# A change to a kernel

A Trainium2 kernel in raw Bass. Each change is traced through the code before it is run; then its result is given, and at the end why.

## The inputs

From the reference program:

~~~python
kernel_name = 'mk_early_fusion_d1_tok_img256_r4_ac461f'
~~~

The reference program's inputs, by name, type and shape:

~~~text
x: float32 [4, 64, 128, 64]
txt: float32 [4, 512, 64]
L0_tok_W: float32 [64, 1152]
L0_attn_ln_gamma: float32 [64]
L0_attn_ln_beta: float32 [64]
L0_attn_Wq: float32 [64, 64]
L0_attn_bq: float32 [64]
L0_attn_Wk: float32 [64, 64]
L0_attn_bk: float32 [64]
L0_attn_Wv: float32 [64, 64]
L0_attn_bv: float32 [64]
L0_attn_Wpos: float32 [64, 64]
L0_attn_u_bias: float32 [4, 16]
L0_attn_v_bias: float32 [4, 16]
L0_attn_Wout: float32 [64, 64]
L0_attn_bout: float32 [64]
L0_ffn_Wq_pk: float32 [64, 512]
L0_ffn_pk_keys: float32 [2, 64, 8, 32]
L0_ffn_Wq: float32 [64, 512]
L0_ffn_keys_table: float32 [32768, 64]
L0_ffn_values_table: float32 [32768, 64]
L0_ffn_Wo: float32 [512, 64]
~~~

## The kernel

This version passes the check below. Parts that the changes do not touch are left out, as marked.

~~~python
from contextlib import ExitStack
import numpy as np
import concourse.bass as bass
from concourse import mybir
F32 = mybir.dt.float32
U32 = mybir.dt.uint32
I32 = mybir.dt.int32
ALU = mybir.AluOpType
ACT = mybir.ActivationFunctionType
AX = mybir.AxisListType
P = 128
B, C, T, V = 4, 64, 128, 64
PATCH, STRIDE = 16, 8
NPATCH = (T + STRIDE - PATCH) // STRIDE + 1
FREQ = PATCH // 2 + 1
D = 64
TXT = 512
S = V * NPATCH + TXT
NT = S // P
NTOK = V * NPATCH // P
H1, DH1 = 4, 16
H2, DH2 = 8, 64
NKEY, TOPK, DKEY = 64, 16, 32
NKV = NKEY * NKEY
EPS = 1e-5
LOWEST = -3.0e38
BANK = 512
SPANS = [(r0, TOPK // (r0 + 1)) for r0 in range(TOPK)]
NCAND = sum(n for _, n in SPANS)
RING = 4
def shape_constants():
# ... lines 32 to 38 left out
    rot = np.stack([np.concatenate([f, g], 0) / root for a in (lo, up)
                    for f, g in ((np.cos(a), np.cos(a)), (-np.sin(a), np.sin(a)))], 1).astype(np.float32)
    rot = np.ascontiguousarray(rot.reshape(D, 4, NT, P).transpose(2, 0, 1, 3))
# ... lines 42 to 48 left out
    iota = np.tile(np.arange(NCAND, dtype=np.float32), (P, 1))
    offs = np.tile(np.repeat(np.arange(H2, dtype=np.float32) * NKV, TOPK), (P, 1))
    p, f = np.arange(PATCH)[None, :], np.arange(FREQ)[:, None]
    t = 2 * np.pi * f * p / PATCH
    dft = (np.concatenate([np.cos(t), -np.sin(t)], 0) / np.sqrt(float(PATCH))).astype(np.float32)
    return {"c_pe": pe, "c_rot": rot, "c_upper": upper, "c_seam": seam, "c_future": future,
            "c_own": own.reshape(P, 3 * H1), "c_iota": iota, "c_offs": offs, "c_dft": dft,
            "c_ident": np.eye(P, dtype=np.float32)}
def steps(first=0, count=NT, after=True):
    order = []
    for t in range(first, first + count):
        a = [("rel", t + 1, h) for h in range(H1)] if after or t + 1 < NT else None
        p = after or t + 2 < NT
        e = [("pk", t - 1, h) for h in range(H2)] if t else []
        late = t > 0
        head = [("mix", t - 1, 6)] * late
        if a:
            order += head + [a[0]] + [("mix", t - 1, 7)] * late + e[0:1] + [("kT", t - 1, 3)] * late
            order += [a[1], ("mix", t, 0)] + e[1:2] + [a[2], ("mix", t, 1)] + e[2:3] + [a[3], ("kT", t, 0)] + e[3:4]
            order += [("project", t + 1), ("mix", t, 2)] + e[4:5] + [("norm", t + 1)]
        else:
            order += head + e[0:1] + [("mix", t - 1, 7), ("kT", t - 1, 3)] + e[1:2] + [("mix", t, 0)] + e[2:3]
            order += [("mix", t, 1), ("kT", t, 0)] + e[3:4] + [("mix", t, 2)] + e[4:5]
        order += [("q", t + 2)] * p + e[5:6]
        order += [("sim", t + 1), ("select", t + 1, 0)] * bool(a) + e[6:7] + [("mix", t, 3), ("kT", t, 1)]
        order += [("select", t + 1, 1)] * bool(a) + e[7:8] + [("rot", t + 2)] * p + [("select", t + 1, 2)] * bool(a)
        order += [("mix", t, 4)] + [("final", t - 1)] * late + [("select", t + 1, 3)] * bool(a)
        order += [("mix", t, 5), ("kT", t, 2)]
    t = NT - 1
    e = [("pk", t, h) for h in range(H2)]
    return order + [e[0], ("mix", t, 6), e[1], ("mix", t, 7), e[2], ("kT", t, 3)] + e[3:] + [("final", t)]
def opening():
    return ([("q", 0), ("rot", 0)] + [("rel", 0, h) for h in range(H1)] + [("project", 0), ("norm", 0), ("q", 1), ("sim", 0),
            ("select", 0, 0), ("select", 0, 1), ("rot", 1), ("select", 0, 2), ("select", 0, 3)])
def tiles_of(step):
    return NT if step[0] == "rel" else step[1] + 1
def numbered(order):
    uses = {"scores": {}, "unit": {}, "turned": {}, "misc": {}, "output": {}}
    total = dict.fromkeys(uses, 0)
    def take(what, key, n=1):
        uses[what][key] = total[what]
        total[what] += n
    for step in order:
        kind, t = step[:2]
        if kind in ("rel", "pk"):
            for what in ("scores", "unit", "output"):
                take(what, step)
            take("turned", step, -(-tiles_of(step) // 4))
        elif kind in ("rot", "sim"):
            take("scores", step)
        elif kind in ("q", "kT"):
            take("misc", step)
        elif kind == "project":
            take("misc", ("ctxT", t))
            take("output", step)
        elif kind == "norm":
            for name in ("xT", "qT", "pkT"):
                take("misc", (name, t))
        elif kind == "final":
            take("misc", ("oT", t))
            take("output", step)
    return uses, total
def next_scores(order, n):
    for i in range(n + 1, len(order)):
        kind, t = order[i][:2]
        if kind in ("rel", "pk", "rot", "sim"):
            source = {"rot": ("q", t), "sim": ("norm", t), "pk": ("kT", t, order[i][-1] // 2)}.get(kind)
            return order[i] if source not in order[n + 1:i] else None
    return None
def program(nc, a, out):
    OPENING, BATCH, LAST = opening(), steps(), steps(after=False)
# ... lines 120 to 123 left out
    def walk_batches(eng, walk):
        def parity(no):
            return lambda what, use: no[what][use] % 2
        walk(OPENING, 0, lambda what, use: opening_no[what][use], parity(opening_no))
        with eng.Fori(0, B - 1) as b:
            walk(BATCH, b, lambda what, use: b * batch_total[what] + (opening_total[what] + batch_no[what][use]),
                 parity(batch_no))
        walk(LAST, B - 1, lambda what, use: (B - 1) * batch_total[what] + opening_total[what] + last_no[what][use],
             parity(last_no))
    with ExitStack() as ctx:
        def sb(name, shape, dt=F32):
            return ctx.enter_context(nc.sbuf_tensor(name, shape, dt))
        def sem(name):
            return ctx.enter_context(nc.semaphore(name))
        ps = ctx.enter_context(nc.psum_tensor("ps", [P, 8 * BANK], F32))
        S_ps = ps[:, 0:4 * BANK]
# ... lines 140 to 142 left out
        M_ps = ps[:, 7 * BANK:8 * BANK]
        REL_OUT, PK_OUT = O_ps[:, 192:256], O_ps[:, 256:320]
        kfeat = sb("kfeat", [P, S])
        xt = [sb(f"xt{i}", [D, P + 1]) for i in range(2)]
        h0 = [sb(f"h0{i}", [P, D]) for i in range(2)]
        v1 = sb("v1", [P, NT, D])
        kT = sb("kT", [P, H2 // 2, S])
# ... lines 150 to 153 left out
        work = union[:, 8192:8192 + 4 * S]
        probs = [work[:, i * S:(i + 1) * S] for i in range(2)]
        probsT = [work[:, (2 + i) * S:(3 + i) * S] for i in range(2)]
        rot_prod = sb("rot_prod", [D, 4 * H1 * P])
        sim = sb("sim", [P, 2 * H2, NKEY])
        sim_rest = sb("sim_rest", [P, 2 * H2, NKEY])
        match = sb("match", [P, 4 * TOPK * NCAND])
        cand_rest = sb("cand_rest", [P, H2, NCAND])
        cand_i = sb("cand_i", [P, H2, NCAND])
        qfeat = union[:, 14336:15872]
        wq2 = sb("wq2", [D, P]); wk2 = sb("wk2", [D, P]); wv = sb("wv", [D, D]); wout = sb("wout", [D, D])
        wpos = sb("wpos", [D, 2, H1, D])
        bq2 = sb("bq2", [P, 1]); uv2 = sb("uv2", [P, 1]); bk2 = sb("bk2", [P, 1]); bquv = sb("bquv", [P, 1])
# ... lines 167 to 182 left out
        embT = kT[0:D, 3, 0:NTOK * P]
        stat = sb("stat", [P, 6, NT])
        tl_n = sb("tl_n", [P, 1, D]); tl_q = sb("tl_q", [P, 1, D])
        qq = sb("qq", [P, P + 1])
        rowmax = sb("rowmax", [P, 2]); rowsum = sb("rowsum", [P, 2]); rowinv = sb("rowinv", [P, 2])
        ctx1 = sb("ctx1", [P, D]); ctxT = sb("ctxT", [D, P]); x2T = sb("x2T", [D, P])
        h1 = [sb(f"h1{i}", [P, D]) for i in range(3)]
        q2T = [sb(f"q2T{i}", [P, 4, P]) for i in range(3)]
        pkT = union[:, 15872:16384].rearrange("p (a b) -> p a b", a=4)
        best = sb("best", [P, 16, TOPK]); best_i = sb("best_i", [P, 16, TOPK], U32)
        i1s = sb("i1s", [P, H2, TOPK])
        cand = sb("cand", [P, H2, NCAND])
        fin = sb("fin", [P, H2, TOPK]); fin_pos = sb("fin_pos", [P, H2, TOPK], U32)
        picked = sb("picked", [P, 4 * TOPK])
        fsum = sb("fsum", [P, H2])
        weight = [sb(f"weight{i}", [P, H2, TOPK]) for i in range(2)]
        index = [sb(f"index{i}", [P, H2 * TOPK], U32) for i in range(2)]
        k2 = sb("k2", [P, H2 // 2, 2 * DH2])
        ao = sb("ao", [P, H2 * DH2]); aoT = sb("aoT", [P, 4, P])
        outt = [sb(f"outt{i}", [P, D]) for i in range(2)]
# ... lines 203 to 210 left out
        scores_free = sem("scores_free")
# ... lines 212 to 219 left out
        output_free = sem("output_free")
# ... lines 221 to 227 left out
        xT_dram = nc.dram_tensor("xT_scratch", (D, B * S + 1), F32, kind="Internal").ap()
        h0_dram = nc.dram_tensor("h0_scratch", (B * S, D), F32, kind="Internal").ap()
        k_dram = nc.dram_tensor("k_scratch", (D, B * S), F32, kind="Internal").ap()
        v_dram = nc.dram_tensor("v_scratch", (B * S, D), F32, kind="Internal").ap()
        scratch = nc.dram_tensor("wtok_scratch", (PATCH, C, D), F32, kind="Internal").ap()
# ... lines 233 to 237 left out
        N_LOADS = 1 + len(small) + len(rowwise) + 1 + 1 + B + 4
        passed = sem("passed")
        def stand(eng):
            eng.sem_inc(passed, 1)
        block = ctx.enter_context(nc.Block())
        @block.sync
        def _(sp):
# ... lines 245 to 262 left out
            for half in range(2):
                sp.dma_start(wtok[half * C:(half + 1) * C, :, :],
                             scratch[half * 8:(half + 1) * 8].rearrange("p c d -> c p d")).then_inc(wtok_in, 16)
            with sp.Fori(0, B // 2) as i:
                for par in range(2):
# ... lines 268 to 276 left out
            sp.wait_ge(pad_stored, 16)
            def load_tile(b, t):
                i = t % 2
                if not (isinstance(b, int) and t < 2 and b == 0):
                    sp.wait_ge(feat_ready, b * NT + t + 1)
                    sp.wait_ge(h0_used, b * NT + t - 1)
                sp.dma_start(rot[i][:], a["c_rot"][t % NT]).then_inc(rot_in[i], 16)
                sp.dma_start(xt[i][:], xT_dram[:, bass.ds(b * S + t * P, P + 1)]).then_inc(xt_in[i], 16)
                sp.dma_start(h0[i][:], h0_dram[bass.ds(b * S + t * P, P), :]).then_inc(h0_in[i], 16)
            def load_batch(b):
                sp.dma_start(kfeat[D:P, :], k_dram[:, bass.ds(b * S, S)]).then_inc(kv_in, 16)
                sp.dma_start(v1[:], v_dram[bass.ds(b * S, S), :].rearrange("(t p) d -> p t d", p=P)).then_inc(kv_in, 16)
            def store_tile(b, t, at):
                sp.wait_ge(output_free, at("output", ("final", t)) + 2)
                sp.dma_start(out[bass.ds(b, 1), t * P:(t + 1) * P, :].rearrange("b p d -> (b p) d"),
                             outt[t % 2][:]).then_inc(out_done[t % 2], 16)
            def walk_sp(order, b, at, parity):
                if order is OPENING:
                    load_batch(0)
                    for t in range(3):
                        load_tile(0, t)
                    return
                for t in range(NT):
                    more = order is BATCH
                    if more or t + 3 < NT:
                        load_tile(b, t + 3)
                    if t == NT - 2 and more:
                        sp.wait_ge(pv_ready, at("unit", ("rel", NT - 1, H1 - 1)) + 3)
                        load_batch(b + 1)
                    if t:
                        store_tile(b, t - 1, at)
                store_tile(b, NT - 1, at)
            walk_batches(sp, walk_sp)
# ... lines 310 to 312 left out
        def _(pool):
            pool.wait_ge(consts_set, 1)
            pool.dma_start(xT_dram[:, B * S:B * S + 1], keys[0:D, 0, 200:201], allow_slow_non_contiguous=True).then_inc(pad_stored, 16)
            with pool.Fori(0, B) as b:
                pool.wait_ge(tok_kept, b + 2)
# ... lines 318 to 341 left out
        def _(pe):
            pe.wait_ge(weights_in, 16 * N_LOADS)
            for c in range(C * D // BANK):
                last = pe.matmul(ps[0:PATCH, c * BANK:(c + 1) * BANK], dft[:], w18[:, c * BANK:(c + 1) * BANK],
                                 start=True, stop=True)
            last.then_inc(w18_used, 1)
            pe.wait_ge(wtok_made, 1)
            pe.wait_ge(wtok_in, 32)
# ... lines 350 to 385 left out
            def walk_pe(order, b, at, parity):
                def misc_slot(use, ahead=0):
                    pe.wait_ge(misc_kept, at("misc", use) + 1 + ahead)
                def score_slot(step):
                    pe.wait_ge(scores_free, at("scores", step) + 1)
                def output_slot(step, ahead=0):
                    pe.wait_ge(output_free, at("output", step) + 1 + ahead)
                def fill_rot(step):
                    t = step[1]
                    misc_slot(("q", t), 1)
                    score_slot(step)
                    stand(pe)
                    for kind in range(2):
                        for v in range(2):
                            for h in range(H1):
                                c = (kind * 2 + v) * BANK + h * P
                                last = pe.matmul(S_ps[0:D, c:c + P], wpos[:, v, h, :], qq[0:D, kind:kind + P],
                                                 start=True, stop=True)
                    last.then_inc(scores_ready, 1)
                def fill_rel(step):
                    _, t, h = step
# ... lines 407 to 409 left out
                    if h == 0 and t == 0:
                        pe.wait_ge(kv_in, b * 32 + (32 if order is OPENING else 64))
                    score_slot(step)
                    seam_at = (t + 1) * P
# ... lines 414 to 424 left out
                    pe.matmul(X_ps[:, P:P + w], qfeat[:, q:q + P], kfeat[:, t * P:t * P + w],
                              start=True, stop=True).then_inc(scores_ready, 1)
                def fill_pk(step):
                    _, t, h = step
                    misc_slot(("kT", t, h // 2), 1)
                    score_slot(step)
                    p0 = (h % 2) * DH2
                    n = (t + 1) * P
                    for c in range(0, n, BANK):
                        e = min(n, c + BANK)
                        last = pe.matmul(S_ps[:, c:e], q2T[t % 3][p0:p0 + DH2, h // 2, :], kT[p0:p0 + DH2, h // 2, c:e],
                                         start=True, stop=True)
                    last.then_inc(scores_ready, 1)
                def fill_sim(step):
                    misc_slot(("pkT", step[1]), 1)
                    score_slot(step)
                    for q in range(4):
                        last = pe.matmul(S_ps[:, q * 4 * NKEY:(q + 1) * 4 * NKEY], pkT[:, q, :], keys[:, q, :],
                                         start=True, stop=True)
                    last.then_inc(scores_ready, 1)
                fill = {"rot": fill_rot, "rel": fill_rel, "pk": fill_pk, "sim": fill_sim}
                def turn(step):
                    tiles = tiles_of(step)
                    pe.wait_ge(scores_free, at("scores", step) + 2)
                    i = parity("unit", step)
                    for g in range(-(-tiles // 4)):
                        bank = T_ps[(parity("turned", step) + g) % 2]
                        pe.wait_ge(turned_kept, at("turned", step) + g + 1)
                        for j in range(4 * g, min(tiles, 4 * g + 4)):
                            last = pe.transpose(bank[:, (j % 4) * P:(j % 4 + 1) * P], probs[i][:, j * P:(j + 1) * P], ident[:])
                        last.then_inc(turned, 1)
                def weigh(step):
                    kind, t, h = step
                    tiles = tiles_of(step)
                    i = parity("unit", step)
                    output_slot(step)
                    for j in range(tiles):
                        if j % 4 == 0:
                            pe.wait_ge(turned_kept, at("turned", step) + j // 4 + 3)
                        if kind == "rel":
                            o, val = O_ps[:, h * DH1:(h + 1) * DH1], v1[:, j, h * DH1:(h + 1) * DH1]
                        else:
                            o, val = O_ps[:, D + i * DH2:D + (i + 1) * DH2], v2[:, j, h, :]
                        last = pe.matmul(o, probsT[i][:, j * P:(j + 1) * P], val, start=(j == 0), stop=(j == tiles - 1))
                    last.then_inc(pv_ready, 1)
                def queries(t):
                    pe.wait_ge(xt_in[t % 2], b * (NT // 2) * 16 + 16 * (t // 2) + 16)
                    misc_slot(("q", t))
                    pe.matmul(M_ps[:, 0:P + 1], wq2[:], xt[t % 2][:], start=True, stop=True).then_inc(misc_ready, 1)
                def project(t):
                    output_slot(("rel", t, H1 - 1), 1)
                    misc_slot(("ctxT", t))
                    stand(pe)
                    pe.transpose(M_ps[0:D, 0:P], ctx1[:], ident[:]).then_inc(misc_ready, 1)
                    misc_slot(("ctxT", t), 1)
                    output_slot(("project", t))
                    stand(pe)
                    pe.matmul(REL_OUT, ctxT[:], wout[:], start=True, stop=True).then_inc(rel_out, 1)
                def norm(t):
                    pe.wait_ge(x2_ready, b * NT + t + 1)
                    misc_slot(("xT", t))
                    stand(pe)
                    pe.transpose(M_ps[0:D, 0:P], tl_n[:, 0, :], ident[:]).then_inc(misc_ready, 1)
                    for use, w in ((("qT", t), wqf), (("pkT", t), wpk)):
                        misc_slot(use)
                        for q in range(4):
                            last = pe.matmul(M_ps[:, q * P:(q + 1) * P], w[:, q * P:(q + 1) * P], x2T[:],
                                             start=True, stop=True)
                        last.then_inc(misc_ready, 1)
                def turn_keys(t, pair):
                    pe.wait_ge(k2_ready, b * (NT * 4) + t * 4 + pair + 1)
                    misc_slot(("kT", t, pair))
                    pe.transpose(M_ps[:, 0:P], k2[:, pair, :], ident[:]).then_inc(misc_ready, 1)
                def final(t):
                    output_slot(("pk", t, H2 - 1), 1)
                    misc_slot(("oT", t))
                    for q in range(4):
                        last = pe.transpose(M_ps[:, q * P:(q + 1) * P], ao[:, q * P:(q + 1) * P], ident[:])
                    last.then_inc(misc_ready, 1)
                    misc_slot(("oT", t), 1)
                    output_slot(("final", t))
                    for q in range(4):
                        last = pe.matmul(PK_OUT, aoT[:, q, :], wo[:, q, :], start=(q == 0), stop=(q == 3))
                    last.then_inc(pk_out, 1)
                other = {"q": queries, "project": project, "norm": norm, "kT": turn_keys, "final": final}
                filled = None
                for n, step in enumerate(order):
                    if step[0] in fill:
                        if filled is None:
                            fill[step[0]](step)
                        if step[0] in ("rel", "pk"):
                            turn(step)
                        filled = next_scores(order, n)
                        if filled:
                            fill[filled[0]](filled)
                        if step[0] in ("rel", "pk"):
                            weigh(step)
                    elif step[0] in other:
                        other[step[0]](*step[1:])
            walk_batches(pe, walk_pe)
        @block.scalar
        def _(act):
            act.sem_inc(scores_free, 1)
# ... lines 528 to 554 left out
            def walk_act(order, b, at, parity):
                def copy_misc(use, dst, src, func=ACT.Copy, **kw):
                    act.wait_ge(misc_ready, at("misc", use) + 1)
                    act.activation(dst, src, func, **kw).then_inc(misc_kept, 1)
                def exps(step):
                    i, n = parity("unit", step), tiles_of(step) * P
                    act.wait_ge(max_ready, at("unit", step) + 1)
                    act.activation(probs[i][:, 0:n], S_ps[:, 0:n], ACT.Exp,
                                   bias=rowmax[:, i:i + 1], accum_out=rowsum[:, i:i + 1]).then_inc(scores_free, 1)
                def copy_turned(step):
                    i, tiles = parity("unit", step), tiles_of(step)
                    act.wait_ge(pv_ready, at("unit", step) + 1)
                    for g in range(-(-tiles // 4)):
                        bank = T_ps[(parity("turned", step) + g) % 2]
                        act.wait_ge(turned, at("turned", step) + g + 1)
                        w = min(tiles - 4 * g, 4) * P
                        act.activation(probsT[i][:, g * BANK:g * BANK + w], bank[:, 0:w], ACT.Copy).then_inc(turned_kept, 1)
                for step in order:
# ... lines 573 to 578 left out
                    elif kind == "project":
                        copy_misc(("ctxT", t), ctxT[:], M_ps[0:D, 0:P])
                        act.wait_ge(var_ready, b * NT + t + 1 + 2 * B)
                        act.activation(stat[:, 3, 0:1], stat[:, 2, 0:1], ACT.Sqrt).then_inc(dev_ready, 1)
                    elif kind == "norm":
                        copy_misc(("xT", t), x2T[:], M_ps[0:D, 0:P])
                        copy_misc(("qT", t), q2T[t % 3][:].rearrange("p a b -> p (a b)"), M_ps, scale=DH2 ** -0.5)
                        copy_misc(("pkT", t), pkT.rearrange("p a b -> p (a b)"), M_ps)
                    elif kind == "sim":
                        act.wait_ge(scores_ready, at("scores", step) + 1)
                        act.activation(sim[:].rearrange("p l k -> p (l k)"), S_ps[:, 0:1024], ACT.Copy).then_inc(scores_free, 1)
                    elif kind == "select" and step[2] == 2:
                        act.wait_ge(exp_asked, b * NT + t + 1)
# ... lines 592 to 598 left out
        def _(dve):
            def layer_norm(src, dst, sq, n, asked):
                mean, ssum, var, dev, inv, tmp = (stat[:, k, 0:n] for k in range(6))
                dve.tensor_reduce(ssum, src, AX.X, ALU.add)
                dve.drain()
                dve.tensor_scalar(mean, ssum, 1.0 / D, None, ALU.mult)
                dve.drain()
                dve.tensor_tensor(dst, src, mean.unsqueeze(2).broadcast_to([P, n, D]), ALU.subtract)
                dve.drain()
                dve.tensor_tensor(sq, dst, dst, ALU.mult)
                dve.drain()
                dve.tensor_reduce(ssum, sq, AX.X, ALU.add)
                dve.drain()
                dve.tensor_scalar(var, ssum, 1.0 / D, EPS, ALU.mult, ALU.add).then_inc(var_ready, 1)
                dve.wait_ge(dev_ready, asked)
                dve.reciprocal(inv, dev)
                dve.drain()
                dve.tensor_tensor(tmp, inv, inv, ALU.mult)
                dve.drain()
                dve.tensor_tensor(tmp, tmp, var, ALU.mult)
                dve.drain()
                dve.tensor_scalar(tmp, tmp, -0.5, 1.5, ALU.mult, ALU.add)
                dve.drain()
                dve.tensor_tensor(inv, inv, tmp, ALU.mult)
                dve.drain()
                dve.tensor_tensor(dst, dst, inv.unsqueeze(2).broadcast_to([P, n, D]), ALU.mult)
                dve.drain()
# ... lines 626 to 646 left out
            def walk_dve(order, b, at, parity):
# ... lines 648 to 662 left out
                def rel_max(t, h):
                    key = ("rel", t, h)
                    par = parity("unit", key)
                    dve.wait_ge(scores_ready, at("scores", key) + 1)
                    t = t % NT
                    stand(dve)
                    dve.copy_predicated(S_ps[:, t * P:(t + 1) * P], upper[:], X_ps[:, 0:P])
                    dve.drain()
                    w = P + 1 if t + 1 < NT else P
                    dve.copy_predicated(S_ps[:, t * P:t * P + w], seam[:, 0:w], X_ps[:, P:P + w])
                    dve.drain()
                    dve.tensor_reduce(rowmax[:, par:par + 1], S_ps[:, 0:S], AX.X, ALU.max, negate=True).then_inc(max_ready, 1)
                def pk_max(t, h):
                    key = ("pk", t, h)
                    par = parity("unit", key)
                    dve.wait_ge(scores_ready, at("scores", key) + 1)
                    dve.tensor_tensor(S_ps[:, t * P:(t + 1) * P], S_ps[:, t * P:(t + 1) * P], future[:], ALU.add)
                    dve.drain()
                    dve.tensor_reduce(rowmax[:, par:par + 1], S_ps[:, 0:(t + 1) * P], AX.X, ALU.max,
                                      negate=True).then_inc(max_ready, 1)
                def normalise(key):
                    kind, t, h = key
                    par = parity("unit", key)
                    dve.wait_ge(pv_ready, at("unit", key) + 3)
                    dve.reciprocal(rowinv[:, par:par + 1], rowsum[:, par:par + 1])
                    dve.drain()
                    if kind == "rel":
                        ins = dve.tensor_scalar(ctx1[:, h * DH1:(h + 1) * DH1], O_ps[:, h * DH1:(h + 1) * DH1],
                                                rowinv[:, par:par + 1], None, ALU.mult)
                    else:
                        ins = dve.tensor_scalar(ao[:, h * DH2:(h + 1) * DH2], O_ps[:, D + par * DH2:D + (par + 1) * DH2],
                                                rowinv[:, par:par + 1], None, ALU.mult)
                    ins.then_inc(output_free, 1)
                def mix_rows(t, h):
                    n = t * H2 + h
                    g = rows[n % RING]
                    dve.wait_ge(gathered[n % RING], b * (NT * H2 // RING * TOPK * 16) + (n // RING + 1) * TOPK * 16)
                    dve.tensor_tensor(g, g, weight[t % 2][:, h, :].unsqueeze(2).broadcast_to([P, TOPK, 2 * DH2]), ALU.mult)
                    dve.drain()
                    gd = g.rearrange("p s d -> p d s")
                    dve.tensor_reduce(k2[:, h // 2, (h % 2) * DH2:(h % 2 + 1) * DH2], gd[:, 0:DH2, :], AX.X, ALU.add)
                    ins = dve.tensor_reduce(v2[:, t, h, :], gd[:, DH2:2 * DH2, :], AX.X, ALU.add).then_inc(rows_free, 1)
                    if h % 2:
                        dve.drain().then_inc(k2_ready, 1)
                def after_attention(t):
                    dve.wait_ge(rel_out, b * NT + t + 1)
                    dve.tensor_tensor(tl_q[:, 0, :], REL_OUT, bout[:], ALU.add).then_inc(output_free, 1)
                    dve.drain()
                    dve.wait_ge(h0_in[t % 2], b * (NT // 2) * 16 + 16 * (t // 2) + 16)
                    dve.tensor_tensor(h1[t % 3][:], tl_q[:, 0, :], h0[t % 2][:], ALU.add).then_inc(h0_used, 1)
                    dve.drain()
                    layer_norm(h1[t % 3][:].unsqueeze(1), tl_n[:], tl_q[:], 1, b * NT + t + 1 + 2 * B)
                    dve.drain().then_inc(x2_ready, 1)
                def select(t, part):
                    if part == 0:
                        dve.wait_ge(scores_free, at("scores", ("sim", t)) + 2)
                        stand(dve)
                        for l in range(2 * H2):
                            dve.max(best[:, l, 0:8], sim[:, l, :])
                        dve.drain()
                        for l in range(2 * H2):
                            dve.match_replace(sim_rest[:, l, :], best[:, l, 0:8], sim[:, l, :], LOWEST)
                            dve.max_index(best_i[:, l, 0:8], best[:, l, 0:8], sim[:, l, :])
                        dve.drain()
                    elif part == 1:
# ... lines 728 to 731 left out
                            dve.max_index(best_i[:, l, 8:16], best[:, l, 8:16], sim_rest[:, l, :])
                        dve.drain()
                        dve.scalar_tensor_tensor(out=i1s[:].rearrange("p h r -> p (h r)"),
                                                 in0=best_i[:, H2:2 * H2, :].rearrange("p h r -> p (h r)"), scalar=float(NKEY),
                                                 in1=offs[:], op0=ALU.mult, op1=ALU.add)
                        dve.drain()
                        for c, first, second in ((cand, best[:, 0:H2, :], best[:, H2:2 * H2, :]),
                                                 (cand_i, best_i[:, 0:H2, :], i1s[:])):
                            done = 0
                            for r0, n in SPANS:
                                if n == 1:
                                    break
                                dve.tensor_tensor(c[:, :, done:done + n], second[:, :, 0:n],
                                                  first[:, :, r0:r0 + 1].broadcast_to([P, H2, n]), ALU.add)
                                done += n
                            dve.tensor_tensor(c[:, :, done:NCAND], first[:, :, r0:TOPK],
                                              second[:, :, 0:1].broadcast_to([P, H2, TOPK - r0]), ALU.add)
                        dve.drain()
                    elif part == 2:
                        for h in range(H2):
                            dve.max(fin[:, h, 0:8], cand[:, h, :])
                        dve.drain()
                        for h in range(H2):
                            dve.match_replace(cand_rest[:, h, :], fin[:, h, 0:8], cand[:, h, :], LOWEST)
                            dve.max_index(fin_pos[:, h, 0:8], fin[:, h, 0:8], cand[:, h, :])
                        dve.drain()
                        for h in range(H2):
                            dve.max(fin[:, h, 8:16], cand_rest[:, h, :])
                        dve.drain()
                        for h in range(H2):
                            dve.max_index(fin_pos[:, h, 8:16], fin[:, h, 8:16], cand_rest[:, h, :])
                        dve.tensor_copy(fsum[:], fin[:, :, 0])
                        dve.drain()
                        dve.tensor_tensor(fin[:], fin[:], fsum[:].unsqueeze(2).broadcast_to([P, H2, TOPK]),
                                          ALU.subtract).then_inc(exp_asked, 1)
                    if part < 2:
                        return
                    half = part - 2
                    hs = slice(4 * half, 4 * half + 4)
                    m = match[:].rearrange("p (j c) -> p j c", c=NCAND)
                    dve.tensor_tensor(m, iota[:].unsqueeze(1).broadcast_to([P, 4 * TOPK, NCAND]),
                                      fin_pos[:, hs, :].rearrange("p h k -> p (h k)").unsqueeze(2)
                                      .broadcast_to([P, 4 * TOPK, NCAND]), ALU.is_equal)
                    dve.drain()
                    m4 = match[:].rearrange("p (h k c) -> p h k c", h=4, k=TOPK)
                    dve.tensor_tensor(m4, m4, cand_i[:, hs, :].unsqueeze(2).broadcast_to([P, 4, TOPK, NCAND]), ALU.mult)
                    dve.drain()
                    dve.tensor_reduce(picked[:], m, AX.X, ALU.add)
                    dve.drain()
                    ins = dve.tensor_copy(index[t % 2][:, half * 4 * TOPK:(half + 1) * 4 * TOPK], picked[:])
                    if part == 2:
                        return
                    ins.then_inc(index_ready, 1)
                    dve.wait_ge(exp_made, b * NT + t + 1)
                    dve.tensor_reduce(fsum[:], fin[:], AX.X, ALU.add)
                    dve.drain()
                    dve.reciprocal(fsum[:], fsum[:])
                    dve.drain()
                    dve.tensor_tensor(weight[t % 2][:], fin[:], fsum[:].unsqueeze(2).broadcast_to([P, H2, TOPK]), ALU.mult)
                    dve.drain()
                def final(t):
                    dve.wait_ge(pk_out, b * NT + t + 1)
                    dve.wait_ge(out_done[t % 2], b * (NT // 2) * 16 + 16 * (t // 2) + 16)
                    dve.tensor_tensor(outt[t % 2][:], PK_OUT, h1[t % 3][:], ALU.add).then_inc(output_free, 1)
                other = {"rot": features, "project": after_attention, "mix": mix_rows, "select": select, "final": final}
                unit = None
                for step in order:
                    if step[0] in ("rel", "pk"):
                        (rel_max if step[0] == "rel" else pk_max)(*step[1:])
                        if unit:
                            normalise(unit)
                        unit = step
                    elif step[0] in other:
                        if unit and step[0] in ("project", "final"):
                            normalise(unit)
                            unit = None
                        other[step[0]](*step[1:])
                        if unit and step[0] in ("mix", "select"):
                            normalise(unit)
                            unit = None
                if unit:
                    normalise(unit)
            walk_batches(dve, walk_dve)
def kernel(**inputs):
    import concourse.bacc as bacc
    from concourse.bass_utils import run_bass_kernel_spmd
    i = {k: np.asarray(v) for k, v in inputs.items()}
    wpos = i["L0_attn_Wpos"]
    turned = wpos.T.reshape(H1, DH1, D)
    folded = np.zeros((D, 2, H1, D), np.float32)
    for h in range(H1):
        folded[h * DH1:(h + 1) * DH1, 0, h] = np.concatenate([turned[h][:, 0::2], turned[h][:, 1::2]], 1)
        folded[h * DH1:(h + 1) * DH1, 1, h] = np.concatenate([turned[h][:, 1::2], turned[h][:, 0::2]], 1)
    bq, u, v = i["L0_attn_bq"], i["L0_attn_u_bias"].reshape(-1), i["L0_attn_v_bias"].reshape(-1)
    bk = i["L0_attn_bk"]
    arrays = {
        "x": i["x"], "txt": i["txt"],
        "w18": i["L0_tok_W"].reshape(D, 2 * FREQ, C).transpose(1, 2, 0).reshape(2 * FREQ, C * D),
        "wq2": np.concatenate([i["L0_attn_Wq"]] * 2, 1), "wk2": np.concatenate([i["L0_attn_Wk"]] * 2, 1),
        "wv": i["L0_attn_Wv"], "wout": i["L0_attn_Wout"], "wpos": folded,
        "bq2": np.concatenate([bq, bq])[:, None], "uv2": np.concatenate([v, u])[:, None],
        "bk2": np.concatenate([bk, bk])[:, None],
        "bv": i["L0_attn_bv"], "bout": i["L0_attn_bout"], "gamma": i["L0_attn_ln_gamma"], "beta": i["L0_attn_ln_beta"],
        "wqf": i["L0_ffn_Wq"], "wpk": i["L0_ffn_Wq_pk"], "wo": i["L0_ffn_Wo"],
        "keys": i["L0_ffn_pk_keys"].transpose(0, 2, 3, 1).reshape(4, 4, DKEY, NKEY),
        "kv": np.concatenate([i["L0_ffn_keys_table"], i["L0_ffn_values_table"]], 1),
        **shape_constants(),
    }
    arrays = {k: np.ascontiguousarray(v) for k, v in arrays.items()}
    nc = bacc.Bacc("TRN2", target_bir_lowering=False, num_devices=1)
    nc.disable_value_cache = True
    aps = {k: nc.dram_tensor(f"in_{k}", v.shape, mybir.dt.from_np(v.dtype), kind="ExternalInput").ap()
           for k, v in arrays.items()}
    out = nc.dram_tensor("out_0", (B, S, D), F32, kind="ExternalOutput").ap()
    program(nc, aps, out)
    r = run_bass_kernel_spmd(nc, [{f"in_{k}": v for k, v in arrays.items()}], core_ids=[0])
    return r.results[0]["out_0"]
~~~

## The check

Each version is built for the chip and then run in the instruction-level simulator with its race detector on. The run must end, and the outputs must be finite and agree with the reference within bounds. A version can fail by a data race, a semaphore race, a deadlock, NaN or inf, wrong values, a read of memory that it has not written, or a refusal by the build. The simulator fills memory that was never written with NaN and refuses most reads of bytes that still belong to an earlier tile.

## Change 1, to the kernel above

~~~diff
--- before.py
+++ after.py
@@ -54,32 +54,31 @@
     return {"c_pe": pe, "c_rot": rot, "c_upper": upper, "c_seam": seam, "c_future": future,
             "c_own": own.reshape(P, 3 * H1), "c_iota": iota, "c_offs": offs, "c_dft": dft,
             "c_ident": np.eye(P, dtype=np.float32)}
-def steps(first=0, count=NT, after=True):
+SELECT_PARTS = 7
+def steps(after=True):
     order = []
-    for t in range(first, first + count):
-        a = [("rel", t + 1, h) for h in range(H1)] if after or t + 1 < NT else None
-        p = after or t + 2 < NT
-        e = [("pk", t - 1, h) for h in range(H2)] if t else []
-        late = t > 0
-        head = [("mix", t - 1, 6)] * late
-        if a:
-            order += head + [a[0]] + [("mix", t - 1, 7)] * late + e[0:1] + [("kT", t - 1, 3)] * late
-            order += [a[1], ("mix", t, 0)] + e[1:2] + [a[2], ("mix", t, 1)] + e[2:3] + [a[3], ("kT", t, 0)] + e[3:4]
-            order += [("project", t + 1), ("mix", t, 2)] + e[4:5] + [("norm", t + 1)]
-        else:
-            order += head + e[0:1] + [("mix", t - 1, 7), ("kT", t - 1, 3)] + e[1:2] + [("mix", t, 0)] + e[2:3]
-            order += [("mix", t, 1), ("kT", t, 0)] + e[3:4] + [("mix", t, 2)] + e[4:5]
-        order += [("q", t + 2)] * p + e[5:6]
-        order += [("sim", t + 1), ("select", t + 1, 0)] * bool(a) + e[6:7] + [("mix", t, 3), ("kT", t, 1)]
-        order += [("select", t + 1, 1)] * bool(a) + e[7:8] + [("rot", t + 2)] * p + [("select", t + 1, 2)] * bool(a)
-        order += [("mix", t, 4)] + [("final", t - 1)] * late + [("select", t + 1, 3)] * bool(a)
-        order += [("mix", t, 5), ("kT", t, 2)]
+    for t in range(NT):
+        row = ([("rel", t + 2, 0), ("mix", t - 1, 6), ("pk", t - 1, 0), ("select", t + 1, 0),
+                ("rel", t + 2, 1), ("mix", t - 1, 7), ("kT", t - 1, 3), ("pk", t - 1, 1), ("select", t + 1, 1),
+                ("rel", t + 2, 2), ("mix", t, 0), ("pk", t - 1, 2), ("select", t + 1, 2),
+                ("rel", t + 2, 3), ("mix", t, 1), ("kT", t, 0), ("pk", t - 1, 3), ("select", t + 1, 3), ("project", t + 2),
+                ("pk", t - 1, 4), ("mix", t, 2), ("norm", t + 2), ("q", t + 3),
+                ("pk", t - 1, 5), ("select", t + 1, 4), ("mix", t, 3), ("kT", t, 1),
+                ("pk", t - 1, 6), ("select", t + 1, 5), ("select", t + 1, 6),
+                ("pk", t - 1, 7), ("sim", t + 2), ("mix", t, 4), ("rot", t + 3), ("final", t - 1), ("mix", t, 5), ("kT", t, 2)])
+        limit = NT + 3 if after else NT
+        order += [s for s in row if 0 <= s[1] < limit]
     t = NT - 1
     e = [("pk", t, h) for h in range(H2)]
     return order + [e[0], ("mix", t, 6), e[1], ("mix", t, 7), e[2], ("kT", t, 3)] + e[3:] + [("final", t)]
 def opening():
-    return ([("q", 0), ("rot", 0)] + [("rel", 0, h) for h in range(H1)] + [("project", 0), ("norm", 0), ("q", 1), ("sim", 0),
-            ("select", 0, 0), ("select", 0, 1), ("rot", 1), ("select", 0, 2), ("select", 0, 3)])
+    order = [("q", 0), ("rot", 0)]
+    for t in range(2):
+        order += [("rel", t, h) for h in range(H1)] + [("project", t), ("norm", t), ("q", t + 1), ("sim", t)]
+        order += [("rot", t + 1)]
+        if t == 0:
+            order += [("select", 0, n) for n in range(SELECT_PARTS)]
+    return order
 def tiles_of(step):
     return NT if step[0] == "rel" else step[1] + 1
 def numbered(order):
@@ -157,7 +156,7 @@
         rot_prod = sb("rot_prod", [D, 4 * H1 * P])
         sim = sb("sim", [P, 2 * H2, NKEY])
         sim_rest = sb("sim_rest", [P, 2 * H2, NKEY])
-        match = sb("match", [P, 4 * TOPK * NCAND])
+        match = sb("match", [P, 2 * TOPK * NCAND])
         cand_rest = sb("cand_rest", [P, H2, NCAND])
         cand_i = sb("cand_i", [P, H2, NCAND])
         qfeat = union[:, 14336:15872]
@@ -186,14 +185,14 @@
         qq = sb("qq", [P, P + 1])
         rowmax = sb("rowmax", [P, 2]); rowsum = sb("rowsum", [P, 2]); rowinv = sb("rowinv", [P, 2])
         ctx1 = sb("ctx1", [P, D]); ctxT = sb("ctxT", [D, P]); x2T = sb("x2T", [D, P])
-        h1 = [sb(f"h1{i}", [P, D]) for i in range(3)]
-        q2T = [sb(f"q2T{i}", [P, 4, P]) for i in range(3)]
+        h1 = [sb(f"h1{i}", [P, D]) for i in range(4)]
+        q2T = [sb(f"q2T{i}", [P, 4, P]) for i in range(4)]
         pkT = union[:, 15872:16384].rearrange("p (a b) -> p a b", a=4)
         best = sb("best", [P, 16, TOPK]); best_i = sb("best_i", [P, 16, TOPK], U32)
         i1s = sb("i1s", [P, H2, TOPK])
         cand = sb("cand", [P, H2, NCAND])
         fin = sb("fin", [P, H2, TOPK]); fin_pos = sb("fin_pos", [P, H2, TOPK], U32)
-        picked = sb("picked", [P, 4 * TOPK])
+        picked = sb("picked", [P, 2 * TOPK])
         fsum = sb("fsum", [P, H2])
         weight = [sb(f"weight{i}", [P, H2, TOPK]) for i in range(2)]
         index = [sb(f"index{i}", [P, H2 * TOPK], U32) for i in range(2)]
@@ -293,14 +292,14 @@
             def walk_sp(order, b, at, parity):
                 if order is OPENING:
                     load_batch(0)
-                    for t in range(3):
+                    for t in range(4):
                         load_tile(0, t)
                     return
                 for t in range(NT):
                     more = order is BATCH
-                    if more or t + 3 < NT:
-                        load_tile(b, t + 3)
-                    if t == NT - 2 and more:
+                    if more or t + 4 < NT:
+                        load_tile(b, t + 4)
+                    if t == NT - 3 and more:
                         sp.wait_ge(pv_ready, at("unit", ("rel", NT - 1, H1 - 1)) + 3)
                         load_batch(b + 1)
                     if t:
@@ -432,7 +431,7 @@
                     n = (t + 1) * P
                     for c in range(0, n, BANK):
                         e = min(n, c + BANK)
-                        last = pe.matmul(S_ps[:, c:e], q2T[t % 3][p0:p0 + DH2, h // 2, :], kT[p0:p0 + DH2, h // 2, c:e],
+                        last = pe.matmul(S_ps[:, c:e], q2T[t % 4][p0:p0 + DH2, h // 2, :], kT[p0:p0 + DH2, h // 2, c:e],
                                          start=True, stop=True)
                     last.then_inc(scores_ready, 1)
                 def fill_sim(step):
@@ -512,12 +511,11 @@
                     if step[0] in fill:
                         if filled is None:
                             fill[step[0]](step)
-                        if step[0] in ("rel", "pk"):
-                            turn(step)
                         filled = next_scores(order, n)
                         if filled:
                             fill[filled[0]](filled)
                         if step[0] in ("rel", "pk"):
+                            turn(step)
                             weigh(step)
                     elif step[0] in other:
                         other[step[0]](*step[1:])
@@ -582,7 +580,7 @@
                         act.activation(stat[:, 3, 0:1], stat[:, 2, 0:1], ACT.Sqrt).then_inc(dev_ready, 1)
                     elif kind == "norm":
                         copy_misc(("xT", t), x2T[:], M_ps[0:D, 0:P])
-                        copy_misc(("qT", t), q2T[t % 3][:].rearrange("p a b -> p (a b)"), M_ps, scale=DH2 ** -0.5)
+                        copy_misc(("qT", t), q2T[t % 4][:].rearrange("p a b -> p (a b)"), M_ps, scale=DH2 ** -0.5)
                         copy_misc(("pkT", t), pkT.rearrange("p a b -> p (a b)"), M_ps)
                     elif kind == "sim":
                         act.wait_ge(scores_ready, at("scores", step) + 1)
@@ -709,13 +707,13 @@
                     dve.tensor_tensor(tl_q[:, 0, :], REL_OUT, bout[:], ALU.add).then_inc(output_free, 1)
                     dve.drain()
                     dve.wait_ge(h0_in[t % 2], b * (NT // 2) * 16 + 16 * (t // 2) + 16)
-                    dve.tensor_tensor(h1[t % 3][:], tl_q[:, 0, :], h0[t % 2][:], ALU.add).then_inc(h0_used, 1)
-                    dve.drain()
-                    layer_norm(h1[t % 3][:].unsqueeze(1), tl_n[:], tl_q[:], 1, b * NT + t + 1 + 2 * B)
+                    dve.tensor_tensor(h1[t % 4][:], tl_q[:, 0, :], h0[t % 2][:], ALU.add).then_inc(h0_used, 1)
+                    dve.drain()
+                    layer_norm(h1[t % 4][:].unsqueeze(1), tl_n[:], tl_q[:], 1, b * NT + t + 1 + 2 * B)
                     dve.drain().then_inc(x2_ready, 1)
                 def select(t, part):
                     if part == 0:
-                        dve.wait_ge(scores_free, at("scores", ("sim", t)) + 2)
+                        dve.wait_ge(scores_free, at("scores", ("sim", t)) + 2 if t != 1 else at("scores", ("rel", 2, 0)) + 1)
                         stand(dve)
                         for l in range(2 * H2):
                             dve.max(best[:, l, 0:8], sim[:, l, :])
@@ -735,6 +733,7 @@
                                                  in0=best_i[:, H2:2 * H2, :].rearrange("p h r -> p (h r)"), scalar=float(NKEY),
                                                  in1=offs[:], op0=ALU.mult, op1=ALU.add)
                         dve.drain()
+                    elif part == 2:
                         for c, first, second in ((cand, best[:, 0:H2, :], best[:, H2:2 * H2, :]),
                                                  (cand_i, best_i[:, 0:H2, :], i1s[:])):
                             done = 0
@@ -747,7 +746,6 @@
                             dve.tensor_tensor(c[:, :, done:NCAND], first[:, :, r0:TOPK],
                                               second[:, :, 0:1].broadcast_to([P, H2, TOPK - r0]), ALU.add)
                         dve.drain()
-                    elif part == 2:
                         for h in range(H2):
                             dve.max(fin[:, h, 0:8], cand[:, h, :])
                         dve.drain()
@@ -760,26 +758,27 @@
                         dve.drain()
                         for h in range(H2):
                             dve.max_index(fin_pos[:, h, 8:16], fin[:, h, 8:16], cand_rest[:, h, :])
+                        dve.drain()
                         dve.tensor_copy(fsum[:], fin[:, :, 0])
                         dve.drain()
                         dve.tensor_tensor(fin[:], fin[:], fsum[:].unsqueeze(2).broadcast_to([P, H2, TOPK]),
                                           ALU.subtract).then_inc(exp_asked, 1)
-                    if part < 2:
+                    if part < 3:
                         return
-                    half = part - 2
-                    hs = slice(4 * half, 4 * half + 4)
+                    q = part - 3
+                    hs = slice(2 * q, 2 * q + 2)
                     m = match[:].rearrange("p (j c) -> p j c", c=NCAND)
-                    dve.tensor_tensor(m, iota[:].unsqueeze(1).broadcast_to([P, 4 * TOPK, NCAND]),
+                    dve.tensor_tensor(m, iota[:].unsqueeze(1).broadcast_to([P, 2 * TOPK, NCAND]),
                                       fin_pos[:, hs, :].rearrange("p h k -> p (h k)").unsqueeze(2)
-                                      .broadcast_to([P, 4 * TOPK, NCAND]), ALU.is_equal)
-                    dve.drain()
-                    m4 = match[:].rearrange("p (h k c) -> p h k c", h=4, k=TOPK)
-                    dve.tensor_tensor(m4, m4, cand_i[:, hs, :].unsqueeze(2).broadcast_to([P, 4, TOPK, NCAND]), ALU.mult)
+                                      .broadcast_to([P, 2 * TOPK, NCAND]), ALU.is_equal)
+                    dve.drain()
+                    m4 = match[:].rearrange("p (h k c) -> p h k c", h=2, k=TOPK)
+                    dve.tensor_tensor(m4, m4, cand_i[:, hs, :].unsqueeze(2).broadcast_to([P, 2, TOPK, NCAND]), ALU.mult)
                     dve.drain()
                     dve.tensor_reduce(picked[:], m, AX.X, ALU.add)
                     dve.drain()
-                    ins = dve.tensor_copy(index[t % 2][:, half * 4 * TOPK:(half + 1) * 4 * TOPK], picked[:])
-                    if part == 2:
+                    ins = dve.tensor_copy(index[t % 2][:, q * 2 * TOPK:(q + 1) * 2 * TOPK], picked[:])
+                    if q < 3:
                         return
                     ins.then_inc(index_ready, 1)
                     dve.wait_ge(exp_made, b * NT + t + 1)
@@ -792,25 +791,22 @@
                 def final(t):
                     dve.wait_ge(pk_out, b * NT + t + 1)
                     dve.wait_ge(out_done[t % 2], b * (NT // 2) * 16 + 16 * (t // 2) + 16)
-                    dve.tensor_tensor(outt[t % 2][:], PK_OUT, h1[t % 3][:], ALU.add).then_inc(output_free, 1)
+                    dve.tensor_tensor(outt[t % 2][:], PK_OUT, h1[t % 4][:], ALU.add).then_inc(output_free, 1)
                 other = {"rot": features, "project": after_attention, "mix": mix_rows, "select": select, "final": final}
-                unit = None
+                waiting = []
                 for step in order:
                     if step[0] in ("rel", "pk"):
+                        if len(waiting) > 1:
+                            normalise(waiting.pop(0))
                         (rel_max if step[0] == "rel" else pk_max)(*step[1:])
-                        if unit:
-                            normalise(unit)
-                        unit = step
+                        waiting.append(step)
                     elif step[0] in other:
-                        if unit and step[0] in ("project", "final"):
-                            normalise(unit)
-                            unit = None
+                        if step[0] in ("project", "final"):
+                            while waiting:
+                                normalise(waiting.pop(0))
                         other[step[0]](*step[1:])
-                        if unit and step[0] in ("mix", "select"):
-                            normalise(unit)
-                            unit = None
-                if unit:
-                    normalise(unit)
+                while waiting:
+                    normalise(waiting.pop(0))
             walk_batches(dve, walk_dve)
 def kernel(**inputs):
     import concourse.bacc as bacc
~~~

### Trace

1. Hunks, in diff order.
   - `steps`: one `row` per t. rel and project run two tiles ahead, q and rot three. Keys with t outside `0 <= s[1] < limit` are dropped.
   - `opening`: tiles 0 and 1, with 7 select parts for tile 0.
   - `match` goes from 4\*TOPK\*NCAND to 2\*TOPK\*NCAND, and `picked` to 32.
   - `h1` and `q2T` have 4 copies and are indexed `t % 4`.
   - SP: 4 tiles loaded in the opening, then `t + 4`; `load_batch` at NT - 3.
   - PE: `turn` moves behind the fill of the next scores.
   - ACT: qT copy to `t % 4`.
   - DVE: a new wait value for select(1,0), parts 1 and 2 split, a drain added, quarters instead of halves, and a `waiting` list of up to two units instead of `unit`.

2. Constants: NPATCH = 16, S = 1536, NT = 12, NCAND = 16+8+5+4+3+2+2+2+8 = 50. SBUF falls by 6400 bytes for `match` and 128 for `picked`, and rises by 256 for `h1` and 2048 for `q2T`. The net is lower, so space closes. Any setup alias of `match` is in left-out lines.

3. Do keys always exist in their own list? BATCH has sim 2..13 and select 1..12, so only sim(1) is missing. The conditional takes `at("scores", ("rel", 2, 0)) + 1` there, and Python does not evaluate the other arm. With `act.sem_inc(scores_free, 1)` at the start, index n plus 1 means all n earlier score uses are free, sim(1) among them. q/rot, project/norm/sim and kT/pk pairs lie in one list. Closed.

4. Parities: the opening has 8 units and 24 turned groups. A batch has 48 + 96 = 144 units and an even number of turned groups. `no[what][use] % 2` stays true.

5. Is `q2T` overwritten early? Row t writes slot (t+2)%4 while pk(t-1) reads (t+3)%4. The next norm, in row t+1, writes (t+3)%4 after pk(t-1,7) on PE. NT%4 = 0 keeps batches aligned. `h1` follows the same pattern, with final(t-1) ahead of project(t+3) on DVE. Both close.

6. Index and weight: select(t+1,3..6) writes parity (t+1)%2, last used by tile t-1. mix(t-1,7) comes earlier in row t and has waited for the gathers. In select, `fin_pos` and `cand_i` stay untouched until part 6, `fin` waits for `exp_made`, and each reduce of `match` is drained before the next part. Closed. The visible `sim` order also closes: ACT writes sim(t+2) only after the pk(t-1,7) max, which follows select(t+1,0) on DVE.

7. SP: load_tile(t+4) needs `h0_used` = t+3, so project(t+2), which is in row t. `load_batch` at t = 9 waits for rel(11,3), also in row 9, before rel(12,0) in row 10. Order holds.

8. PE: does `turn` behind the fill let `probs` be overwritten? Fill(u+2) is issued in step u+1, after turn(u) and weigh(u). The Trainium skill (TensorE page) states that matmuls complete in program order, so exps(u+2) comes after turn(u) has read `probs`. Closed.

9. Output counter. `output_slot` waits for `at("output", step) + 1`; `store_tile` waits for final's index + 2 as its own completion. `project` and PE `final` wait for index + 2 as "this unit normalised". All of these fit one initial increment: with fewer, the first weigh could never start; with more, the +2 waits would not cover their own producer. So weigh(u+1) cannot start until normalise(u) has incremented `output_free`.

10. DVE list between two maxes. After max(u+1), `waiting` = [u, u+1]. normalise(u) runs only at max(u+2), project, final, or the end. The question is whether any DVE step in between waits on PE work behind weigh(u+1).
   - rel(3,0) through pk(0,3) in row 1: only mix and select lie between. mix waits for gathers. select(2,0) waits for sim(2), done in row 0. No PE dependence on the blocked weigh.
   - project(3): pops everything first. Fine.
   - select(2,6) waits for `exp_made`. ACT reaches select(2,2) after pk(0,2), whose weigh has long passed. Fine.
   - The last stretch of the row: `("pk", t - 1, 7), ("sim", t + 2), ("mix", t, 4), ("rot", t + 3), ("final", t - 1)`.

11. Run row 1, b = 0, through that stretch on DVE. After project(3) the list is empty. pk(0,4) gives [4]; pk(0,5) gives [4,5]; pk(0,6) pops 4 and gives [5,6]; pk(0,7) pops 5 and gives [6,7]. sim is not in `other`. mix(1,4) does not normalise any more, since the lines `if unit and step[0] in ("mix", "select")` were removed. Next is rot(4), which is `features`: only project and final empty the list, so DVE enters `features` with pk(0,6) not normalised.

12. PE over the same stretch. At pk(0,7), `next_scores` returns sim(3), as its source norm(3) lies behind. PE fills it, turns pk(0,7), then runs weigh(pk(0,7)) with `output_slot(step)`. Output index k for pk(0,7) needs count k+1, and pk(0,6) has not incremented, so the count is k. PE stops there. rot(4) would be filled only in PE's next step, sim(3), where `next_scores` gives rot(4).

13. Does `features` need that fill? Its body is left out, but it is the DVE consumer mapped to "rot". The rot products are written by `fill_rot` into `S_ps` and announced by `last.then_inc(scores_ready, 1)`. The features for rel(4) cannot be computed without them. DVE waits for rot(4)'s fill, PE waits for normalise(pk(0,6)), and that sits behind `features` on DVE, at final(0). The cycle is closed.

14. Why earlier parts escape: in the opening and row 0 no pk unit exists, and project empties the list before rot. Row 1 is the first with pk units after project, and every run reaches it. ACT cannot help: it copies pk(0,7)'s turned groups and sim(3), and neither touches `output_free`.

15. Ranking: no earlier race was found in the buffers and counters. The cycle at row 1, tile 0, head 7 holds on every schedule, as both queues are in order. The forecast is a hang there. The left-out body of `features` is the only uncertainty, and its data need already implies the wait.

Verdict before the run: it deadlocks (chance of passing: 5 in 100).

### Result

The version deadlocked.

~~~text
DeadlockException: Deadlock detected!
simulate(): machine quiescent with 6 timeline(s) still parked — deadlock:
  Core 0: DVE waits for PE, PE waits for DVE.
  The program has branches, so an instruction said to be still to come may never run.
  Core 0: DVE is stuck at I-42309 (FusedRegOps, just before kernel.py:650): scores_ready (Sem132) is 32 and must be >= 33. PE I-6727 (Matmult, kernel.py:424) adds 1 on each pass of its loop, and PE is stuck in that loop at I-40098; 322 more instructions would add to it.
  Core 0: PE is stuck at I-40098 (FusedRegOps, just before kernel.py:467): output_free (Sem145) is 27 and must be >= 28. DVE I-28932 (TensorScalarPtr, kernel.py:688) adds 1 on each pass of its loop, and DVE is stuck in that loop at I-42309; 325 more instructions would add to it.
  Core 0: SP is stuck at I-39742 (FusedRegOps, just before kernel.py:290): output_free (Sem145) is 27 and must be >= 30. DVE I-28932 (TensorScalarPtr, kernel.py:688) adds 1 on each pass of its loop, and DVE is stuck in that loop at I-42309; 325 more instructions would add to it.
  Core 0: ACT is stuck at I-23014 (Activation, kernel.py:556): misc_ready (Sem138) is 27 and must be >= 28. PE I-7027 (Matmult, kernel.py:496) adds 1 on each pass of its loop, and PE is stuck in that loop at I-40098; 228 more instructions would add to it.
  Core 0: PL is stuck at I-1764 (EventSemaphore, just before kernel.py:336): rows_free (Sem155) is 17 and must be >= 18. DVE I-28952 (TensorReduce, kernel.py:702) adds 1 on each pass of its loop, and DVE is stuck in that loop at I-42309; 191 more instructions would add to it.
~~~

## Trying a fix

Steps 11 to 13 found it: DVE's `scores_ready` 32 lacks rot(4)'s 33rd increment, and PE's `output_free` 27 lacks normalise(pk(0,6)), needed for pk(0,7)'s 28. SP, ACT and PL wait downstream. The repair must empty `waiting` before `features`, as for project and final.

~~~diff
--- before.py
+++ after.py
@@ -802,5 +802,5 @@
                         waiting.append(step)
                     elif step[0] in other:
-                        if step[0] in ("project", "final"):
+                        if step[0] in ("rot", "project", "final"):
                             while waiting:
                                 normalise(waiting.pop(0))
~~~

At rot(4) DVE now normalises pk(0,6), which releases weigh(pk(0,7)), then normalises pk(0,7). PE reaches the sim step and fills rot(4), so neither wait depends on `features`. The order of `output_free` increments and all totals stay the same, and no space is added. In the opening the list is already empty at each rot. The remaining risk is a race in later rows or at a batch boundary, likely involving left-out lines, that the hang hid. Chance of passing: 77 in 100.

The patched version passed the check.

The run confirms that emptying `waiting` at rot ends the cycle and that no second fault stops the program; the patched version was not run on a chip. "The repair must empty `waiting`" is too strong: popping pk(0,6) alone releases weigh(pk(0,7)). The patch cures the hang. It makes `features` wait for no further work on PE: weigh(pk(0,7)) already stands ahead of rot(4)'s fill in PE's queue, and `features` waits for that fill anyway. No other printed place needs mending.

## Why change 1 failed

The rule comes from the code: a queue may hold back a release only while nothing that it waits for lies behind the other queue's wait for that release. Before the change, `normalise(unit)` ran right after the next max at the latest, so DVE entered `features` with at most pk(t-1,7) held. PE filled rot in the step of pk(t-1,7), ahead of that unit's weigh, so the fill waited for no release that DVE held. The new row puts sim between pk(t-1,7) and rot, which moves rot's fill behind that weigh, and with `waiting` two units could be held there. A chip would hang too, as the waits are in the program.

The trace in hindsight. Steps 11 to 13 decided it and hold. Step 13 inferred the wait inside the left-out `features`; the message places DVE there, short of the rot(4) fill, which settles it. Step 9 inferred one initial increment of `output_free` without a printed line; a count of 27 with 26 uses freed (0 to 25) bears it out. The trace named no second fault, and the run of the patched version showed none. Its closings on `q2T`, `probs`, index and loads fit the patched version, which keeps those lines.

To carry over. When a change lets a consumer hold back more than one release, walk every step type that waits on the producer, not only those that add to the list, and check whether the producer must first get the held release.
